# A change to a kernel

A Trainium2 kernel in raw Bass. Each change is traced through the code before it is run; then its result is given, and at the end why.

## The inputs

From the reference program:

~~~python
kernel_name = 'mk_gnn_preln_d2_gnn_r32_069f83'
~~~

The reference program's inputs, by name, type and shape:

~~~text
x: float32 [3125, 256]
src: int32 [50000]
dst: int32 [50000]
edge_type_16: int32 [50000]
edge_weight1: float32 [50000, 1]
L0_gnn_W_pool: float32 [256, 256]
L0_gnn_b_pool: float32 [256]
L0_gnn_W_self: float32 [256, 256]
L0_gnn_b_self: float32 [256]
L0_gnn_W_neigh: float32 [256, 256]
L0_gnn_b_neigh: float32 [256]
L1_gnn_task_embedding: float32 [256]
L1_gnn_edge_emb: float32 [16, 256]
L1_gnn_msg_W: float32 [256, 256]
L1_gnn_msg_b: float32 [256]
L1_gnn_att_W1: float32 [1024, 256]
L1_gnn_att_b1: float32 [256]
L1_gnn_att_W2: float32 [256, 1]
L1_gnn_att_b2: float32 [1]
L1_gnn_edge_scale: float32 []
L1_gnn_ma_W1: float32 [256, 512]
L1_gnn_ma_b1: float32 [512]
L1_gnn_ma_W2: float32 [512, 512]
L1_gnn_ma_b2: float32 [512]
L1_gnn_up_W1: float32 [512, 256]
L1_gnn_up_b1: float32 [256]
L1_gnn_up_W2: float32 [256, 256]
L1_gnn_up_b2: float32 [256]
L1_gnn_ua_W1: float32 [256, 512]
L1_gnn_ua_b1: float32 [512]
L1_gnn_ua_W2: float32 [512, 512]
L1_gnn_ua_b2: float32 [512]
L1_gnn_ln_g: float32 [256]
L1_gnn_ln_b: float32 [256]
~~~

## The kernel

This version passes the check below. Parts that the changes do not touch are left out, as marked.

~~~python
import concourse.bass as bass
from concourse import mybir
from contextlib import ExitStack
from itertools import count
def gnn_two_layers(nc, A, out):
    fp32, bf16, i32 = mybir.dt.float32, mybir.dt.bfloat16, mybir.dt.int32
    ALU, ACT, AX = mybir.AluOpType, mybir.ActivationFunctionType, mybir.AxisListType
    P = 128
    N, D = A["x"].shape
    E = A["src"].shape[0]
    TY = A["L1_gnn_edge_emb"].shape[0]
    WIN = P - TY
    NT = -(-N // WIN)
    LAST = N - (NT - 1) * WIN
    GN = 4
    NG = NT // GN
    assert NG * GN == NT and D == 2 * P
    ROW = 512
# ... lines 19 to 23 left out
    AW = D + TY
    NB = ER * ROW // BLK
    SG = 4
# ... lines 27 to 35 left out
    GW = SG * P
    CH = -(-E // P)
# ... lines 38 to 45 left out
    hist_d = nc.dram_tensor("hist_d", [P * CH + 1, D], fp32, kind="Internal").ap()
# ... lines 47 to 54 left out
    pm_d = nc.dram_tensor("pm_d", [NT * WIN, 2 * D], fp32, kind="Internal").ap()
    hb_d = nc.dram_tensor("hb_d", [NT * WIN, D], fp32, kind="Internal").ap()
    def bc(ap2, m):
        p, n = ap2.shape
        return ap2.rearrange("p (a n) -> p a n", a=1).to_broadcast([p, m, n])
# ... lines 60 to 65 left out
    with top:
# ... lines 67 to 71 left out
        ident = sbt("ident", [P, P], fp32)
        iof = sbt("iof", [P, P], fp32)
        pcol = sbt("pcol", [P, 1], fp32)
# ... lines 75 to 78 left out
        up = sbt("up", [P, NT * D], fp32)
        cols = sbt("cols", [P, 20], fp32)
# ... lines 81 to 86 left out
        rpart = halves[0:TY, 0:3 * D]
# ... lines 88 to 90 left out
        def bank(b, n=1):
            return ps[:, b * 512:(b + n) * 512]
        mc = sbt("mc", [P, 2 * D], fp32)
        em = sbt("em", [TY, D], fp32)
# ... lines 95 to 111 left out
        with b1:
# ... lines 113 to 116 left out
            def sem(name):
                first_sems.append(nc.alloc_semaphore(name))
                return first_sems[-1]
# ... lines 120 to 205 left out
            def _(eng):
# ... lines 207 to 217 left out
                for i in range(NG + 2):
                    if i + 1 < NG:
                        root(i + 1)
                    if i < NG:
                        eng.wait_ge(nb_ready, i + 1)
                        for t in tiles(i):
                            ins = eng.activation(up[0:WIN, t * D:(t + 1) * D], x[:, t * D:(t + 1) * D], ACT.Relu,
                                                 scale=rs[:, t:t + 1], bias=nb[:, t:t + 1])
# ... lines 226 to 232 left out
                    if i >= 2:
# ... lines 234 to 237 left out
                        eng.activation(hpo[o % 2][:, :], hpb[o % 2][:, :], ACT.Relu).then_inc(hpo_ready, 1)
            @block.gpsimd
            def _(eng):
                eng.memset(ident[:, :], 0.0).then_inc(id_set, 1)
# ... lines 242 to 254 left out
            def _(eng):
# ... lines 256 to 262 left out
                for i in range(NG + 1):
                    if i < NG:
                        eng.wait_ge(h_ready, i + 1)
                        to = bank(2 * (i % 2), 2)
                        for k in range(GN):
                            for hf in range(2):
                                at = (i * GN + k) * D + hf * P
# ... lines 270 to 272 left out
                    if i >= 1:
# ... lines 274 to 279 left out
                        for k in range(GN):
                            for hf in range(2):
                                ins = eng.matmul(bank(4 + 2 * (o % 2), 2)[0:WIN, k * D:(k + 1) * D],
                                                 hT[o % 2][:, (k * 2 + hf) * WIN:(k * 2 + hf + 1) * WIN],
                                                 wpT[:, hf * D:(hf + 1) * D], start=hf == 0, stop=hf == 1)
                        ins.then_inc(mm_ready, 1)
            @block.vector
            def _(eng):
# ... lines 288 to 296 left out
                eng.tensor_copy(pcol[:, :], pc_i[:, :]).then_inc(io_read, 1)
                eng.wait_ge(io_read, 1)
                eng.tensor_scalar(tri[:, :], iof[0:WIN, 0:WIN], pcol[0:WIN, :], None, ALU.is_ge)
                eng.tensor_scalar(wrap[:, :], pcol[:, :], float(WIN), float(-WIN), ALU.is_ge, ALU.mult).then_inc(io_read, 1)
                eng.wait_ge(io_read, 2)
                eng.tensor_tensor(pcol[:, :], pcol[:, :], wrap[:, :], ALU.add).then_inc(io_read, 1)
# ... lines 303 to 313 left out
                def scales(i):
                    g = slice(i * GN, (i + 1) * GN)
# ... lines 316 to 318 left out
                    eng.scalar_tensor_tensor(out=nb[:, g], in0=mv3[:, g, 0], scalar=-1.0, in1=rs[:, g],
                                             op0=ALU.mult, op1=ALU.mult).then_inc(nb_ready, 1)
                stats(0)
                for i in range(NG + 2):
# ... lines 323 to 326 left out
                    if i >= 2:
# ... lines 328 to 333 left out
                        eng.tensor_tensor(hpb[o % 2][:, :].rearrange("p (k d) -> p k d", k=GN),
                                          bank(4 + 2 * (o % 2), 2)[0:WIN, :].rearrange("p (k d) -> p k d", k=GN),
                                          bc(bpool[:, :], GN), ALU.add).then_inc(evac, 1)
        def has(g):
            return 0 <= g < NGR
        def wait(eng, sem, n):
            if n > 0:
                eng.wait_ge(sem, n)
# ... lines 342 to 352 left out
        keep = acc[0:WIN, after_nt + D:after_nt + D + NT]
        end_i = acc[0:WIN, after_nt + D + NT:after_nt + D + 2 * NT].bitcast(i32)
        SMALL = [after_nt + D + 2 * NT]
# ... lines 356 to 361 stand in the diff
                return sbt(name, shape, dt, b2)
            def s2(name, shape, dt, n=2):
                return [sbt(f"{name}{r}", shape, dt, b2) for r in range(n)]
            second_sems = []
            def sem2(name):
                second_sems.append(nc.alloc_semaphore(name))
                return second_sems[-1]
# ... lines 369 to 391 left out
            tied = up[:, 2560:2560 + NT * WIN]
# ... lines 393 to 427 left out
            flds = acc[:, 0:FLD * GW]
            flds3 = flds[0:NGR, :].rearrange("p (f e) -> p f e", f=FLD)
            row_n, row_t = (acc[0:NGR, c:c + GW // 2].bitcast(bf16) for c in (5640, 5640 + GW // 2))
            v1 = s("v1", [P, 8], fp32)
            v3 = s("v3", [P, 2], fp32)
            c1 = s("c1", [P, 2], fp32)
            maw1, maw2, uaw1, uaw2 = (acc[:, a * D:b * D] for a, b in ((0, 4), (4, 12), (12, 16), (16, 24)))
            vw, taskB, c1B, embT = (up[:, a:b] for a, b in ((0, 512), (736, 768), (768, 800), (800, 832)))
# ... lines 436 to 441 stand in the diff
            stepped = sem2("stepped")
            saved = [sem2(f"saved{r}") for r in range(RINGH)]
            hot_made = sem2("hot_made")
# ... lines 445 to 485 left out
            gain_ready = sem2("gain_ready")
            rows_in = sem2("rows_in")
            late_in = sem2("late_in")
# ... lines 489 to 494 stand in the diff
            X0, XS = 6, 26
            X_PUT, X_MM, X_ADD = X0 + LATE, X0 + LATE + 2, X0 + 2 * LATE + 2
            B0, BS, RINGB = 72, 5, 6
# ... lines 498 to 512 left out
            def at(j, first, stride, n):
# ... lines 514 to 531 left out
            def _(eng):
# ... lines 533 to 537 left out
                for f, name in ((1, "dst"), (0, "src"), (2, "edge_type_16")):
                    to = nat_ii[:, f * ROW:(f + 1) * ROW]
                    eng.dma_start(to[0:main, :], A[name][0:main * ROW].rearrange("(p e) -> p e", e=ROW)).then_inc(edges_in, 16)
                    for r in range(main, ER):
                        n = min(ROW, E - r * ROW)
                        eng.dma_start(to[r:r + 1, 0:n], A[name][r * ROW:r * ROW + n].rearrange("(p e) -> p e", p=1)).then_inc(edges_in, 16)
                eng.wait_ge(link_set, 1)
                eng.dma_start(link_d.rearrange("(p o) -> p o", o=1), edge[:, 6:7]).then_inc(link_out, 16)
                eng.dma_start(hist_d[P * CH:P * CH + 1, :], zrow[:, :]).then_inc(link_out, 16)
# ... lines 547 to 550 left out
                for q in range(NHJ):
                    for j0, j1 in stores(q):
                        eng.wait_ge(stepped, j1)
                        eng.dma_start(hist_d[0:P * CH, :].rearrange("(p j) f -> p (j f)", p=P)[:, j0 * D:j1 * D],
# ... lines 555 to 588 left out
                    if q == 24:
# ... lines 590 to 592 left out
                        eng.dma_start(ab1, prow(A["L1_gnn_att_b1"], TY)).then_inc(rows_in, 16)
# ... lines 594 to 605 left out
            def _(eng):
# ... lines 607 to 609 left out
                for q in range(NGJ):
                    if q >= RINGG:
                        eng.wait_ge(stepped, (q - RINGG + 1) * GJ)
                    for j in range(q * GJ, min(CH, (q + 1) * GJ)):
                        eng.indirect_dma_start(row_at(j), None, hp_d[:, :],
                                               bass.IndirectOffsetOnAxis(ap=chain_src[:, j:j + 1], axis=0)).then_inc(got[q % RINGG], 16)
# ... lines 616 to 618 left out
                    if q == 33:
                        eng.wait_ge(want_in, 32)
                        eng.wait_ge(blk_out, 32)
                        for c in range(RC):
                            eng.indirect_dma_start(recs[:, c * FLD * BLK:(c + 1) * FLD * BLK], None, blocks_d[:, :],
                                                   bass.IndirectOffsetOnAxis(ap=want[:, c:c + 1], axis=0)).then_inc(recs_in, 16)
                for r in range(RINGH):
# ... lines 626 to 631 stand in the diff
                    eng.wait_ge(vec_ready, n + 1)
                    for f in range(4):
                        ins = eng.activation(v1[:, n * 4 + f:n * 4 + f + 1], bank(4 + n)[:, f:f + 1], ACT.Gelu, bias=b1s[:, f:f + 1])
                    ins.then_inc(vec_taken, 1)
                def second_layer(n, b2s):
                    eng.wait_ge(vec_ready, 3 + n)
                    for f in range(4):
                        ins = eng.activation(v2[:, n * 4 + f:n * 4 + f + 1], bank(6 + n)[:, f:f + 1], ACT.Identity, bias=b2s[:, f:f + 1])
# ... lines 640 to 642 left out
                for j in range(CH):
# ... lines 644 to 646 left out
                    eng.activation(row_at(j), row_at(j), ACT.Copy, scale=chain_w[:, j:j + 1]).then_inc(gw_ready, 1)
# ... lines 648 to 651 left out
                    i = at(j, X_PUT, XS, NG)
# ... lines 653 to 667 left out
            def _(eng):
                eng.wait_ge(w_in, 32)
                for n in range(2):
                    for kin in range(2):
                        for o in range(2):
                            ins = eng.transpose(bank(n)[:, kin * D + o * P:kin * D + o * P + P],
                                                wraw[:, ((n + 1) * 2 + o) * D + kin * P:((n + 1) * 2 + o) * D + kin * P + P], ident[:, :])
                    ins.then_inc(wT_ps, 1)
                def turn_h(i):
                    if i >= 1:
                        eng.wait_ge(hT_ready, i)
                    for k in range(GN):
                        for hf in range(2):
                            c = (i * GN + k) * D + hf * P
                            ins = eng.transpose(bank(4, 2)[:, k * 256 + hf * WIN:k * 256 + (hf + 1) * WIN],
                                                up[0:WIN, c:c + P], ident[0:WIN, 0:WIN])
                    ins.then_inc(t_ready, 1)
                def self_product(i):
# ... lines 686 to 690 left out
                    for k in range(GN):
                        for hf in range(2):
                            ins = eng.matmul(bank(6, 2)[0:WIN, k * D:(k + 1) * D],
                                             hT[i % 2][:, (k * 2 + hf) * WIN:(k * 2 + hf + 1) * WIN],
                                             wsT[:, hf * D:(hf + 1) * D], start=hf == 0, stop=hf == 1)
# ... lines 696 to 715 left out
                def turn_weights():
# ... lines 717 to 723 left out
                    ins.then_inc(tps, 1)
                def type_rows():
# ... lines 726 to 732 left out
                    ins.then_inc(tps, 1)
                def message_weights():
# ... lines 735 to 739 left out
                    ins.then_inc(tps, 1)
# ... lines 741 to 744 left out
                    ins.then_inc(tps, 1)
                def type_messages():
# ... lines 747 to 752 left out
                    ins.then_inc(tps, 1)
# ... lines 754 to 808 left out
            def _(eng):
# ... lines 810 to 829 left out
                eng.tensor_scalar(edge[:, 6:7], edge[:, 5:6], -1.0, NEG, ALU.add, ALU.mult).then_inc(link_set, 1)
# ... lines 831 to 886 left out
                def slots(part):
# ... lines 888 to 911 left out
                    if part == 3:
                        for k in range(SG):
                            ins = eng.scalar_tensor_tensor(out=junk[0:NGR, 256 + k * (NT + 1):256 + (k + 1) * (NT + 1)], in0=iof[0:NGR, 0:NT + 1],
                                                           scalar=wf[:, k:k + 1], in1=fb[:, :], op0=ALU.is_equal, op1=ALU.mult,
                                                           accum_out=sb0[:, k:k + 1])
                        eng.tensor_scalar(w0[:, :], wf[:, :], float(WIN), None, ALU.mult)
                        eng.tensor_scalar(w_i[:, :], wf[:, :], float(NT - 1), None, ALU.min)
                        after(eng.tensor_tensor(cp[:, :], jf[:, :], cp[:, :], ALU.subtract))
                        after(eng.scalar_tensor_tensor(out=sb0[:, :], in0=cp[:, :], scalar=float(RB), in1=sb0[:, :],
                                                       op0=ALU.mult, op1=ALU.add))
# ... lines 922 to 940 left out
                def take_field(f):
# ... lines 942 to 945 left out
                    else:
                        at = {2: 0, 1: 1}[f]
                        eng.tensor_copy(edgef4[:, :, at, :], src).then_inc(cols_taken, 1)
                def batch(q):
# ... lines 950 to 952 left out
                    jj = slice(q * BJ, q * BJ + n)
                    eng.tensor_tensor(node_hot[r][:, 0:n * WIN].rearrange("p (k c) -> p k c", k=n), bc(iop[:, 0:WIN], n),
                                      bi(low[:, jj], WIN), ALU.is_equal)
                    eng.tensor_tensor(win_hot[r][:, 0:n * NT].rearrange("p (k c) -> p k c", k=n), bc(iop[:, 0:NT], n),
                                      bi(quo[:, jj], NT), ALU.is_equal).then_inc(hot_made, 1)
                def weights(part):
                    if part == 0:
                        eng.wait_ge(tps, 1)
                        eng.wait_ge(task_in, 16 * 11)
                        for k in range(2):
                            eng.tensor_copy(taskB[:, k * TY:(k + 1) * TY], task[:, k:k + 1].to_broadcast([P, TY]))
                        eng.tensor_copy(msgwT, bank(1))
                        eng.tensor_copy(embT, bank(3)[:, 0:2 * TY]).then_inc(tv, 2)
                    if part == 1:
                        eng.wait_ge(gain_ready, 2)
                        after(eng.tensor_scalar(gain[:, :], gain[:, :], 0.5, 1.0, ALU.mult, ALU.add))
                        eng.tensor_tensor(v3[:, :], gain[:, 0:2], gain[:, 2:4], ALU.mult)
                        ins = eng.tensor_tensor(c1[:, :], msgb, gain[:, 0:2], ALU.mult)
                        after(ins)
                        after(eng.tensor_tensor(c1[:, :], c1[:, :], v2[:, 2:4], ALU.add))
                        after(eng.tensor_tensor(c1[:, :], c1[:, :], gain[:, 2:4], ALU.mult))
                        for k in range(2):
                            ins = eng.tensor_copy(c1B[:, k * TY:(k + 1) * TY], c1[:, k:k + 1].to_broadcast([P, TY]))
                        for k in range(2):
                            ins = eng.tensor_scalar(vw[:, k * D:(k + 1) * D], upw1[:, (2 + k) * D:(3 + k) * D], v3[:, k:k + 1], None, ALU.mult)
                        ins.then_inc(tv, 1)
                    if part == 2:
                        eng.wait_ge(rows_in, 16)
                        eng.wait_ge(tps, 2)
                        after(eng.tensor_tensor(rsb, bank(3)[0:TY, 0:D], ab1, ALU.add))
                        after(eng.tensor_copy(rpart[:, 0:D], rsb))
                        after(eng.tensor_tensor(rres, rsb, rpart[:, 0:D], ALU.subtract))
                    if part == 3:
                        after(eng.tensor_copy(rpart[:, D:2 * D], rres))
                        after(eng.tensor_tensor(rres2, rres, rpart[:, D:2 * D], ALU.subtract))
                        after(eng.tensor_copy(rpart[:, 2 * D:3 * D], rres2))
                    if part == 4:
                        eng.wait_ge(tps, 4)
                        eng.tensor_tensor(c2[:, :], bank(6)[:, 0:2], c2[:, :], ALU.add)
# ... lines 992 to 998 stand in the diff
                    after(eng.tensor_scalar(tied_w[:, :], iof[:, 0:NT], edge[:, 9:10], edge[:, 8:9], ALU.is_equal, ALU.mult))
                def ends(part):
                    if part == 0:
                        eng.wait_ge(hot_used, NBJ)
                        eng.tensor_copy(cnt_n[:, :], bank(2)[0:WIN, 0:NT]).then_inc(cnt_taken, 1)
                    if part == 1:
                        eng.wait_ge(ends_in, 1)
                        eng.tensor_scalar(keep, bank(3)[0:WIN, 0:NT], -1.0, NEG, ALU.add, ALU.mult)
# ... lines 1007 to 1010 left out
                    if part == 2:
                        eng.tensor_scalar(end_z[:, :], cnt_n[:, :], 0.0, None, ALU.is_equal)
                        after(eng.tensor_scalar(end_t[:, :], end_f[:, :], -1.0, float(P * CH + 1), ALU.mult, ALU.add))
                        after(eng.tensor_tensor(end_t[:, :], end_t[:, :], end_z[:, :], ALU.mult))
                        after(eng.scalar_tensor_tensor(out=end_f[:, :], in0=end_f[:, :], scalar=-1.0, in1=end_t[:, :],
                                                       op0=ALU.add, op1=ALU.add))
                        eng.tensor_copy(end_i, end_f[:, :]).then_inc(ends_out, 1)
                set_pads()
                for j in range(CH):
# ... lines 1020 to 1028 left out
                    i = at(j, X_ADD, XS, NG)
# ... lines 1030 to 1049 left out
                    q = at(j, B0, BS, NBJ)
# ... lines 1051 to 1056 left out
                    t = at(j, J_LAST, 1, NT)
                    if t is not None:
                        ins = eng.tensor_scalar(tied[:, t * WIN:(t + 1) * WIN], tied_b[:, :], tied_w[:, t:t + 1], None, ALU.mult)
# ... lines 1060 to 1062 left out
                for hf in range(2):
                    o = hf * (P + 1)
                    eng.tensor_tensor_scan(run[:, o + 1:o + P + 1], link[:, :], bank(4)[:, hf * P:(hf + 1) * P], -NEG,
# ... lines 1066 to 1071 left out
        qw3 = qw[:, :].rearrange("p (w c) -> p w c", w=NT)
# ... lines 1073 to 1075 left out
        with b34:
            def s(name, shape, dt):
                return sbt(name, shape, dt, b34)
            def sem(name):
                return b34.enter_context(nc.semaphore(name))
            RING = 6
            LAG = 3
            KG = 2
            gbuf = s("gbuf", [P, (RING - 1) * SG * SW], fp32)
            gath = [gbuf[:, r * SG * SW:(r + 1) * SG * SW] for r in range(RING - 1)] + [attw[:, :]]
            pm = [gbuf[0:WIN, r * GN * 2 * D:(r + 1) * GN * 2 * D] for r in range(2)]
            h, hb, ngb = ([gbuf[0:WIN, (4 + 2 * n + r) * GN * D:(5 + 2 * n + r) * GN * D] for r in range(2)] for n in range(3))
            placed = s("placed", [P, 3 * SG * WIN], fp32)
            place = [placed[:, r * SG * WIN:(r + 1) * SG * WIN] for r in range(3)]
            qr = placed[0:WIN, 0:GN * D]
            qr3 = qr.rearrange("p (k d) -> p k d", k=GN)
# ... lines 1092 to 1102 stand in the diff
            n_put = sem("n_put")
            types_in = sem("types_in")
            consts_in = sem("consts_in")
            n_ready = sem("n_ready")
# ... lines 1107 to 1118 left out
            pm_a = sem("pm_a")
            pm_v = sem("pm_v")
            pm_out = [sem(f"pm_out{r}") for r in range(2)]
# ... lines 1122 to 1124 left out
            q_mid = sem("q_mid")
            q_low = sem("q_low")
            x_biased = sem("x_biased")
            acc_zero = sem("acc_zero")
# ... lines 1129 to 1134 stand in the diff
            logit_ready = sem("logit_ready")
            delta_ready = sem("delta_ready")
            ew_ready = sem("ew_ready")
            match_ready = sem("match_ready")
# ... lines 1139 to 1148 left out
            def pair_cols(p):
                return up[:, p * 2 * ACW0:(p + 1) * 2 * ACW0].rearrange("p (k h n) -> p k h n", k=2, h=2)
            def slots_in(g):
# ... lines 1152 to 1176 stand in the diff
                        eng.wait_ge(hot_ready, g - KG)
                    cols_n = (min(g + KG, NGR) - g) * GW
                    key_r = key[n % 2][:, 0:cols_n]
                    eng.dma_start(key_r[0:WIN, :], prow(node_row_d[g * GW:g * GW + cols_n], WIN)).then_inc(key_in[n % 2], 16)
                    eng.dma_start(key_r[WIN:P, :], prow(type_row_d[g * GW:g * GW + cols_n], TY)).then_inc(key_in[n % 2], 16)
                eng.wait_ge(types_in, 16)
                eng.wait_ge(consts_in, 48)
# ... lines 1184 to 1215 stand in the diff
                biases(NG - 1)
                eng.wait_ge(n_ready, NG)
                eng.wait_ge(hb_ready, NG)
                eng.wait_ge(x_biased, NG)
                eng.memset(acc[0:WIN, :], 0.0).then_inc(acc_zero, 1)
                eng.wait_ge(n_turned, NG)
                eng.wait_ge(t_ready, NG)
                put_all(eng)
                for g in range(NGR):
# ... lines 1225 to 1228 left out
                    for k in range(slots_in(g)):
                        eng.indirect_dma_start(gath3(g % RING)[:, k, 0:2 * D], None, pm_d[:, :],
                                               bass.IndirectOffsetOnAxis(ap=srcs[:, g * SG + k:g * SG + k + 1], axis=0))\
                           .then_inc(got[g % RING], 16)
            @block.tensor
            def _(eng):
# ... lines 1235 to 1241 left out
                def turn_n(i):
                    eng.wait_ge(merged, i + 1)
                    if i >= 1:
                        eng.wait_ge(n_put, i)
# ... lines 1246 to 1252 stand in the diff
                    for k in range(GN):
                        for hf in range(2):
                            at = (i * GN + k) * ACW0 + hf * WIN
                            ins = eng.matmul(bank(0, 2)[0:WIN, k * D:(k + 1) * D], acc[:, at:at + WIN],
                                             wn[:, hf * D:(hf + 1) * D], start=hf == 0, stop=hf == 1)
                    ins.then_inc(n_ready, 1)
                def turn_h(i):
                    eng.wait_ge(h_ready, i + 1)
                    if i >= 1:
                        eng.wait_ge(pm_a, 2 * i)
                        eng.wait_ge(pm_v, 2 * i)
                    for k in range(GN):
                        for hf in range(2):
                            ins = eng.transpose(bank(4, 2)[:, k * 256 + hf * WIN:k * 256 + (hf + 1) * WIN],
                                                h[i % 2][:, k * D + hf * P:k * D + hf * P + P], ident[0:WIN, 0:WIN])
                    ins.then_inc(t_ready, 1)
                def messages(i):
                    eng.wait_ge(hT_ready, i + 1)
                    for k in range(GN):
                        at = (i * GN + k) * ACW0
                        for half, w in enumerate((attw[:, 0:2 * D], mc[:, :])):
                            for hf in range(2):
                                ins = eng.matmul(bank(4 + k)[0:WIN, half * D:(half + 1) * D], up[:, at + hf * WIN:at + (hf + 1) * WIN],
                                                 w[:, hf * D:(hf + 1) * D], start=hf == 0, stop=hf == 1)
                        ins.then_inc(pm_ready, 1)
                def keys_q(i):
                    if i >= 2:
                        eng.wait_ge(q_res, i - 1)
                    for k in range(GN):
                        at = (i * GN + k) * ACW0
                        for hf in range(2):
                            ins = eng.matmul(bank(2 * (i % 2), 2)[0:WIN, k * D:(k + 1) * D], up[:, at + hf * WIN:at + (hf + 1) * WIN],
                                             attw[:, (2 + hf) * D:(3 + hf) * D], start=hf == 0, stop=hf == 1)
# ... lines 1286 to 1302 left out
                eng.wait_ge(pm_a, 2 * NG)
                eng.wait_ge(pm_v, 2 * NG)
                def edge_step(g, r, n):
                    if has(g):
                        w = windows(eng, g)
                        wait(eng, gelu_ready, (g - 1) * 2)
                        if pair_of(g - 1) is not None:
                            eng.wait_ge(u_out, pair_of(g - 1) + 1)
                        eng.wait_ge(hot_ready, g + 1)
                        eng.wait_ge(got[r], n * (16 * SG) + 16 * slots_in(g))
                        for k in range(slots_in(g)):
                            to = bank(2 * (g % 2), 2)[:, k * D:(k + 1) * D]
                            for part in range(3):
                                eng.matmul(to, hot[g % 2][:, k * P:(k + 1) * P],
                                           qw[:, bass.ds(w[k] * (3 * D) + part * D, D)], start=part == 0, stop=False)
                            ins = eng.matmul(to, ident[:, :], gath3(r)[:, k, 0:D], start=False, stop=True)
# ... lines 1319 to 1323 left out
                    if p is not None:
                        eng.wait_ge(gelu_ready, g * 2)
                        for f in range(2):
                            to = bank(2 * ((g + 1) % 2))[:, f * ACW0:(f + 1) * ACW0]
                            for hf in range(2):
                                ins = eng.matmul(to, upw1[:, hf * D + f * P:hf * D + (f + 1) * P],
                                                 pair_cols(p)[:, :, hf, :], start=hf == 0, stop=hf == 1)
                        ins.then_inc(u_ready, 1)
                    if has(g - 2):
                        q = (g - 2) % RING
                        eng.wait_ge(place_ready, g - 1)
                        for k in range(slots_in(g - 2)):
                            wait(eng, summed, (g - 3) * SG + k + 1)
# ... lines 1337 to 1340 left out
            def _(eng):
                def put_n(i):
                    eng.wait_ge(n_turned, i + 1)
                    eng.activation(acc[:, i * GN * ACW0:(i + 1) * GN * ACW0].rearrange("p (k c) -> p k c", k=GN),
                                   bank(2, 2).rearrange("p (k c) -> p k c", k=GN)[:, :, 0:ACW0], ACT.Copy).then_inc(n_put, 1)
                def rows_h(i):
# ... lines 1347 to 1350 left out
                    for k in range(GN):
                        t = i * GN + k
                        ins = eng.activation(h[i % 2][:, k * D:(k + 1) * D], x[:, t * D:(t + 1) * D], ACT.Relu,
                                             scale=rs[:, t:t + 1], bias=nb[:, t:t + 1])
                    ins.then_inc(h_ready, 1)
                def take(i, k):
                    if k == 0 and i >= 2:
                        eng.wait_ge(pm_out[i % 2], 16 * (i // 2))
                    eng.wait_ge(pm_ready, GN * i + k + 1)
                    eng.activation(pm[i % 2][:, k * 2 * D:(k + 1) * 2 * D], bank(4 + k)[0:WIN, :], ACT.Copy).then_inc(pm_a, 1)
# ... lines 1361 to 1369 left out
                for i in range(NG + 1):
                    if i < NG:
                        eng.wait_ge(q_ready, i + 1)
                        eng.activation(qw3[0:WIN, i * GN:(i + 1) * GN, 0:D], rows_by_k(bank(2 * (i % 2), 2)[0:WIN, :]), ACT.Copy)\
                           .then_inc(q_hi, 1)
# ... lines 1375 to 1382 stand in the diff
                            eng.activation(gath3(r)[:, 2 * half:2 * half + 2, 0:D],
                                           bank(2 * (g % 2) + half).rearrange("p (k d) -> p k d", k=2), ACT.Gelu)\
                               .then_inc(gelu_ready, 1)
                    p = pair_of(g)
                    if p is not None:
                        eng.wait_ge(u_ready, p + 1)
                        for f in range(2):
                            from_f = bank(2 * ((g + 1) % 2))[:, f * ACW0:(f + 1) * ACW0]
                            ins = eng.activation(pair_cols(p)[:, :, f, :], from_f.rearrange("p (k n) -> p k n", k=2),
                                                 ACT.Identity, bias=c2[:, f:f + 1])
                        ins.then_inc(u_out, 1)
                    if has(g - 1):
                        q = (g - 1) % 3
                        eng.wait_ge(logit_ready, g)
                        eng.activation(logit[q][:, :], logit[q][:, :], ACT.Tanh, bias=b2c[:, :]).then_inc(delta_ready, 1)
                        eng.wait_ge(delta_ready, g)
                        eng.activation(logit[q][:, :], logit[q][:, :], ACT.Identity, scale=esc[:, :], bias=onec).then_inc(ew_ready, 1)
                        eng.wait_ge(ew_ready, g)
                        eng.wait_ge(match_ready, g)
                        for k in range(slots_in(g - 1)):
                            at = place[q][:, k * WIN:(k + 1) * WIN]
                            ins = eng.activation(at, at, ACT.Copy, scale=logit[q][:, k:k + 1])
                        ins.then_inc(place_ready, 1)
                over_groups(edge_step, RING, 1)
# ... lines 1407 to 1418 stand in the diff
                def rows_x(i):
                    eng.wait_ge(n_ready, i + 1)
                    xg = x[:, i * GN * D:(i + 1) * GN * D]
# ... lines 1422 to 1431 left out
                    g = slice(i * GN, (i + 1) * GN)
                    eng.tensor_scalar(ve[:, g], mv3[:, g, 1], 1e-5, None, ALU.add).then_inc(var_ready, 1)
                def shifts(i):
                    g = slice(i * GN, (i + 1) * GN)
                    eng.wait_ge(rs_ready, i + 1)
                    eng.scalar_tensor_tensor(out=nb[:, g], in0=mv3[:, g, 0], scalar=-1.0, in1=rs[:, g],
                                             op0=ALU.mult, op1=ALU.mult).then_inc(nb_ready, 1)
                def take(i, k):
                    if k == 1 and i >= 2:
                        eng.wait_ge(pm_out[i % 2], 16 * (i // 2))
                    eng.wait_ge(pm_ready, GN * i + k + 1)
                    eng.tensor_copy(pm[i % 2][:, k * 2 * D:(k + 1) * 2 * D], bank(4 + k)[0:WIN, :]).then_inc(pm_v, 1)
# ... lines 1444 to 1447 left out
                for i in range(NG):
                    eng.wait_ge(t_ready, i + 1)
                    eng.tensor_copy(up[:, i * GN * ACW0:(i + 1) * GN * ACW0].rearrange("p (k c) -> p k c", k=GN),
# ... lines 1451 to 1459 left out
                for i in range(NG):
                    win = slice(i * GN, (i + 1) * GN)
                    wait(eng, q_low, i)
                    eng.wait_ge(q_hi, i + 1)
                    eng.tensor_tensor(qr3, rows_by_k(bank(2 * (i % 2), 2)[0:WIN, :]), qw3[0:WIN, win, 0:D], ALU.subtract).then_inc(q_res, 1)
                    eng.wait_ge(q_mid, i + 1)
                    eng.tensor_tensor(qw3[0:WIN, win, 2 * D:3 * D], qr3, qw3[0:WIN, win, D:2 * D], ALU.subtract).then_inc(q_low, 1)
# ... lines 1467 to 1477 stand in the diff
                        for k in range(slots_in(g - LAG)):
                            to = acc[0:WIN, bass.ds(w[k] * AW, AW)]
                            eng.wait_ge(sums_ready, (g - LAG) * SG + k + 1)
                            wait(eng, summed, (g - LAG) * SG + k)
                            eng.tensor_tensor(to, bank(4 + k)[0:WIN, 0:AW], to, ALU.add).then_inc(summed, 1)
                    if has(g):
                        e0 = g * (2 * SG)
# ... lines 1485 to 1492 stand in the diff
                                eng.wait_ge(gelu_ready, g * 2 + k // 2 + 1)
                            zk = gath3(r)[:, k, 0:D]
                            ins = eng.tensor_tensor_reduce(zk, zk, w2b[:, :], 1.0, 0.0, ALU.mult, ALU.add, logit[r % 3][:, k:k + 1])
# ... lines 1496 to 1498 left out
        with b5:
# ... lines 1500 to 1503 left out
            def sem(name):
                return b5.enter_context(nc.semaphore(name))
# ... lines 1506 to 1509 left out
            tt = s2("tt", [TY, GW4], fp32)
# ... lines 1511 to 1562 left out
            def _(eng):
                for i in range(NG):
                    g = slice(i * GN, (i + 1) * GN)
# ... lines 1566 to 1568 left out
            def _(eng):
                def turn_types(i):
# ... lines 1571 to 1573 left out
                    for k in range(GN):
                        at = (i * GN + k) * AW + D
# ... lines 1576 to 1578 left out
                def update(i):
# ... lines 1580 to 1582 left out
                    for f in range(2):
                        to = bank(2 + f)
                        eng.matmul(to[:, 0:GW4], em[:, f * P:(f + 1) * P], tt[i % 2][:, :], start=True, stop=False)
                        for k in range(GN):
                            at = (i * GN + k) * AW + f * P
# ... lines 1588 to 1609 left out
            def _(eng):
# ... lines 1611 to 1619 left out
                def take_types(i):
# ... lines 1621 to 1623 left out
                    eng.activation(tt[i % 2][:, :], bank(i % 2)[0:TY, 0:GW4], ACT.Copy).then_inc(tt_out, 1)
# ... lines 1625 to 1648 left out
            def _(eng):
# ... lines 1650 to 1682 left out
                def shifts(i):
                    g = slice(i * GN, (i + 1) * GN)
                    eng.wait_ge(rs_ready, i + 1)
                    eng.scalar_tensor_tensor(out=nb[:, g], in0=mv3[:, g, 0], scalar=-1.0, in1=rs[:, g],
                                             op0=ALU.mult, op1=ALU.mult).then_inc(nb_ready, 1)
                def put(i):
                    for n, (k0, k1) in enumerate(parts[i]):
# ... lines 1690 to 1692 left out
                        eng.tensor_tensor(y3, y3, bc(lng[:, :], k1 - k0), ALU.mult).then_inc(gained, 1)
# ... lines 1694 to 1726 left out
~~~

## The check

Each version is built for the chip and then run in the instruction-level simulator with its race detector on. The run must end, and the outputs must be finite and agree with the reference within bounds. A version can fail by a data race, a semaphore race, a deadlock, NaN or inf, wrong values, a read of memory that it has not written, or a refusal by the build. The simulator fills memory that was never written with NaN and refuses most reads of bytes that still belong to an earlier tile.

## Change 1, to the kernel above

~~~diff
--- before.py
+++ after.py
@@ -356,6 +356,13 @@
         for cols_of in (D, D, NT * 6, NT * 2, NT, NT, NT):
             SMALL.append(SMALL[-1] + cols_of)
         assert SMALL[-1] <= NT * AW and SMALL[0] <= 13 * ROW
+        def first_rows(i):
+            return up[0:WIN, i * GN * D:(i + 1) * GN * D]
+        def node_rows(eng, i, to):
+            for k in range(GN):
+                t = i * GN + k
+                eng.indirect_dma_start(to[:, k * D:(k + 1) * D], None, hist_d[:, :],
+                                       bass.IndirectOffsetOnAxis(ap=end_i[:, t:t + 1], axis=0)).then_inc(ngot[i % 2], 16)
         b2 = ExitStack()
         with b2:
             def s(name, shape, dt):
@@ -436,6 +443,7 @@
             ab1, emb, rsb, rres = (up[0:TY, a:a + D] for a in (1024, 1280, 1536, 1792))
             rres2 = up[0:TY, 2048:2304]
             msgw, msgwT = (up[:, a * D:b * D] for a, b in ((24, 26), (26, 28)))
+            ngot = [sem2(f"ngot{r}") for r in range(2)]
             prep = sem2("prep")
             got = [sem2(f"got{r}") for r in range(RINGG)]
             gw_ready = sem2("gw_ready")
@@ -489,6 +497,7 @@
             attw_in = sem2("attw_in")
             tps = sem2("tps")
             tv = sem2("tv")
+            em_taken = sem2("em_taken")
             T_TASK, T_EMB, T_VW, T_MC = range(1, 5)
             block = b2.enter_context(nc.Block())
             LATE = 22
@@ -626,6 +635,10 @@
                     eng.wait_ge(saved[r], 16 * sum(len(stores(q)) for q in range(r, NHJ, RINGH)))
                 eng.wait_ge(link_out, 32)
                 eng.wait_ge(ends_out, 1)
+                eng.wait_ge(tps, 5)
+                eng.wait_ge(em_taken, 1)
+                for i in range(2):
+                    node_rows(eng, i, first_rows(i))
             @block.scalar
             def _(eng):
                 def first_layer(n, b1s):
@@ -992,7 +1005,7 @@
                         eng.tensor_copy(mc[:, :], bank(7)).then_inc(tv, 1)
                     if part == 5:
                         eng.wait_ge(tps, 5)
-                        eng.tensor_copy(em[:, :], bank(5)[0:TY, 0:D])
+                        eng.tensor_copy(em[:, :], bank(5)[0:TY, 0:D]).then_inc(em_taken, 1)
                 def tie():
                     first = slice(0, 1)
                     eng.tensor_scalar(tied_b[:, :], iof[:, 0:WIN], low[:, first], None, ALU.is_equal)
@@ -1092,11 +1105,10 @@
             key = [wn[:, :].bitcast(bf16), s("key", [P, KG * GW], bf16)[:, :]]
             hot = [halves[:, 0:GW], halves[:, GW:2 * GW]]
             logit = [s(f"logit{r}", [P, SG], fp32) for r in range(3)]
-            onec = cols[:, 0:1]
+            onec, minus_p = cols[:, 0:1], cols[:, 1:2]
             upb2, lnb, st, mv, ve, rs, nb = (acc[0:WIN, a:b] for a, b in zip(SMALL[:-1], SMALL[1:]))
             st3 = st.rearrange("p (t c) -> p t c", t=NT)
             mv3 = mv.rearrange("p (t c) -> p t c", t=NT)
-            ngot = [sem(f"ngot{r}") for r in range(2)]
             chosen = sem("chosen")
             merged = sem("merged")
             n_turned = sem("n_turned")
@@ -1129,6 +1141,7 @@
             one_set = sem("one_set")
             got = [sem(f"got1_{r}") for r in range(RING)]
             key_in = [sem(f"key_in{r}") for r in range(2)]
+            apart = sem("apart")
             hot_ready = sem("hot_ready")
             z_ready = sem("z_ready")
             gelu_ready = sem("gelu_ready")
@@ -1152,25 +1165,34 @@
                 return min(SG, USED - g * SG)
             def gath3(r):
                 return gath[r].rearrange("p (k c) -> p k c", k=SG)
+            def node_rows_of(i):
+                return first_rows(i) if i < 2 else ngb[i % 2]
             def rows_by_k(t):
                 return t.rearrange("p (k d) -> p k d", k=GN)
+            def pm_parts(i):
+                return [(0, GN)] if i < NG - 1 else [(0, GN // 2), (GN // 2, GN)]
             def put_all(eng):
                 for r in range(2):
                     eng.wait_ge(hb_out[r], 16 * len(range(r, NG, 2)))
-                    eng.wait_ge(pm_out[r], 16 * len(range(r, NG, 2)))
+                    eng.wait_ge(pm_out[r], 16 * sum(len(pm_parts(i)) for i in range(r, NG, 2)))
             @block.sync
             def _(eng):
+                eng.wait_ge(ngot[1], 16 * GN)
                 eng.dma_start(upb2, prow(A["L1_gnn_up_b2"], WIN)).then_inc(consts_in, 16)
                 eng.dma_start(lnb, prow(A["L1_gnn_ln_b"], WIN)).then_inc(consts_in, 16)
                 eng.dma_start(lng[:, :], prow(A["L1_gnn_ln_g"], WIN)).then_inc(consts_in, 16)
-                eng.dma_start(qw3[WIN:P, :, :], bc(rpart, NT)).then_inc(types_in, 16)
                 for i in range(NG):
                     rows = slice(i * GN * WIN, (i + 1) * GN * WIN)
                     eng.wait_ge(hb_ready, i + 1)
                     eng.dma_start(hb_d[rows, :].rearrange("(k p) d -> p k d", p=WIN), rows_by_k(hb[i % 2])).then_inc(hb_out[i % 2], 16)
-                    eng.wait_ge(pm_a, 2 * (i + 1))
-                    eng.wait_ge(pm_v, 2 * (i + 1))
-                    eng.dma_start(pm_d[rows, :].rearrange("(k p) d -> p k d", p=WIN), rows_by_k(pm[i % 2])).then_inc(pm_out[i % 2], 16)
+                    for k0, k1 in pm_parts(i):
+                        eng.wait_ge(pm_a, 2 * i + k1 // 2)
+                        eng.wait_ge(pm_v, 2 * i + k1 // 2)
+                        rows = slice((i * GN + k0) * WIN, (i * GN + k1) * WIN)
+                        eng.dma_start(pm_d[rows, :].rearrange("(k p) d -> p k d", p=WIN), rows_by_k(pm[i % 2])[:, k0:k1, :])\
+                           .then_inc(pm_out[i % 2], 16)
+                    if i == 3:
+                        eng.dma_start(qw3[WIN:P, :, :], bc(rpart, NT)).then_inc(types_in, 16)
                 eng.wait_ge(n_ready, NG)
                 for n, g in enumerate(range(0, NGR, KG)):
                     if n >= 2:
@@ -1184,32 +1206,26 @@
                 put_all(eng)
             @block.gpsimd
             def _(eng):
-                def node_rows(i):
-                    if i >= 2:
-                        eng.wait_ge(n_turned, i - 1)
-                    for k in range(GN):
-                        t = i * GN + k
-                        eng.indirect_dma_start(ngb[i % 2][:, k * D:(k + 1) * D], None, hist_d[:, :],
-                                               bass.IndirectOffsetOnAxis(ap=end_i[:, t:t + 1], axis=0)).then_inc(ngot[i % 2], 16)
                 def root(i):
                     g = slice(i * GN, (i + 1) * GN)
                     eng.wait_ge(var_ready, i + 1)
                     eng.tensor_tensor(rs[:, g], ve[:, g], power[:, 0:GN], ALU.pow).then_inc(rs_ready, 1)
                 def biases(i):
+                    if i == 0:
+                        eng.wait_ge(consts_in, 48)
                     if i >= 2:
                         eng.wait_ge(hb_out[i % 2], 16 * (i // 2))
                     eng.wait_ge(h_ready, i + 1)
                     eng.tensor_tensor(rows_by_k(hb[i % 2]), rows_by_k(h[i % 2]), bc(upb2, GN), ALU.add).then_inc(hb_ready, 1)
                     xg = x3[:, i * GN:(i + 1) * GN, :]
                     eng.tensor_tensor(xg, xg, bc(lnb, GN), ALU.add).then_inc(x_biased, 1)
-                node_rows(0)
-                node_rows(1)
                 eng.memset(power[:, :], -0.5).then_inc(power_set, 1)
                 eng.wait_ge(power_set, 1)
-                eng.wait_ge(consts_in, 48)
                 for i in range(NG):
                     if i + 2 < NG:
-                        node_rows(i + 2)
+                        if i >= 2:
+                            eng.wait_ge(n_turned, i + 1)
+                        node_rows(eng, i + 2, ngb[i % 2])
                     root(i)
                     if i >= 1:
                         biases(i - 1)
@@ -1246,7 +1262,7 @@
                     for k in range(GN):
                         for hf in range(2):
                             ins = eng.transpose(bank(2, 2)[:, k * 256 + hf * WIN:k * 256 + (hf + 1) * WIN],
-                                                ngb[i % 2][:, k * D + hf * P:k * D + hf * P + P], ident[0:WIN, 0:WIN])
+                                                node_rows_of(i)[:, k * D + hf * P:k * D + hf * P + P], ident[0:WIN, 0:WIN])
                     ins.then_inc(n_turned, 1)
                 def neigh(i):
                     eng.wait_ge(n_put, i + 1)
@@ -1375,8 +1391,19 @@
                     if i >= 1:
                         eng.wait_ge(q_res, i)
                         eng.activation(qw3[0:WIN, (i - 1) * GN:i * GN, D:2 * D], qr3, ACT.Copy).then_inc(q_mid, 1)
-                eng.wait_ge(one_set, 1)
+                eng.wait_ge(one_set, 2)
+                eng.wait_ge(types_in, 16)
+                def match_keys(g):
+                    n, at = g // KG, g % KG * GW
+                    eng.wait_ge(key_in[n % 2], (n // 2 + 1) * 32)
+                    wait(eng, gelu_ready, (g - 1) * 2)
+                    eng.activation(hot[g % 2], key[n % 2][:, at:at + GW], ACT.Abs, bias=minus_p).then_inc(apart, 1)
+                    eng.wait_ge(apart, g + 1)
+                    eng.activation(hot[g % 2], hot[g % 2], ACT.Relu, scale=-1.0, bias=onec).then_inc(hot_ready, 1)
+                match_keys(0)
                 def edge_step(g, r, n):
+                    if has(g + 1):
+                        match_keys(g + 1)
                     if has(g):
                         for half in range(2):
                             eng.wait_ge(z_ready, g * 2 + half + 1)
@@ -1407,12 +1434,13 @@
             @block.vector
             def _(eng):
                 eng.memset(onec, 1.0).then_inc(one_set, 1)
+                eng.tensor_scalar(minus_p, pcol[:, 0:1], -1.0, None, ALU.mult).then_inc(one_set, 1)
                 def merge(i):
                     eng.wait_ge(ngot[i % 2], (i // 2 + 1) * (16 * GN))
                     eng.wait_ge(chosen, i + 1)
                     for k in range(GN):
                         t = i * GN + k
-                        nk = ngb[i % 2][:, k * D:(k + 1) * D]
+                        nk = node_rows_of(i)[:, k * D:(k + 1) * D]
                         ins = eng.scalar_tensor_tensor(out=nk, in0=bank(0, 2)[0:WIN, k * D:(k + 1) * D],
                                                        scalar=keep[:, t:t + 1], in1=nk, op0=ALU.add, op1=ALU.max)
                     ins.then_inc(merged, 1)
@@ -1467,11 +1495,6 @@
                 eng.wait_ge(q_low, NG)
                 eng.wait_ge(types_in, 16)
                 eng.wait_ge(acc_zero, 1)
-                def match_keys(g):
-                    n, at = g // KG, g % KG * GW
-                    eng.wait_ge(key_in[n % 2], (n // 2 + 1) * 32)
-                    eng.tensor_scalar(hot[g % 2], key[n % 2][:, at:at + GW], pcol[:, 0:1], None, ALU.is_equal).then_inc(hot_ready, 1)
-                match_keys(0)
                 def edge_step(g, r, n):
                     if has(g - LAG):
                         w = windows(eng, g - LAG)
@@ -1485,8 +1508,6 @@
                         eng.tensor_tensor(gath3(r)[:, :, 2 * D:SW], bc(iof[:, 0:TY], SG), bi(edgef[:, e0:e0 + SG], TY), ALU.is_equal)
                         eng.tensor_tensor(place[r % 3][:, :].rearrange("p (k t) -> p k t", k=SG), bc(iof[:, 0:WIN], SG),
                                           bi(edgef[:, e0 + SG:e0 + 2 * SG], WIN), ALU.is_equal).then_inc(match_ready, 1)
-                    if has(g + 1):
-                        match_keys(g + 1)
                     if has(g):
                         for k in range(slots_in(g)):
                             if k % 2 == 0:
~~~

### Trace

1. Inventory, in diff order.
- `first_rows(i)` names `up[0:WIN, i*1024:(i+1)*1024]`. `node_rows` issues GN = 4 indirect DMAs, each adding 16 to `ngot[i % 2]`.
- `ngot` moves to the second block's `sem2`. `em_taken` is new.
- The second block's gpsimd gains waits on `tps` 5 and `em_taken` 1, then `node_rows` for 0 and 1. The `em` copy increments `em_taken`.
- `minus_p` is `cols[:, 1:2]`. `apart` is new. Groups 0 and 1 use `first_rows`, later ones `ngb`.
- The last `pm` store splits in two. Sync first waits on `ngot[1]` 64. The `types_in` load moves after `i == 3`.
- Gpsimd's `node_rows(i+2)` waits on `n_turned` only for `i >= 2`. The `consts_in` wait moves into `biases(0)`.
- `match_keys` moves from vector to scalar as Abs then Relu.

2. What do the early gathers overwrite? They write `up` columns 0 to 2047 on WIN partitions. `vw` (0:512), `taskB`, `c1B`, `embT` and `ab1` to `rres` (1024 to 2047) lie there. `rres2` begins at 2048 and `tied` at 2560, both outside. Tensor reads are covered by `eng.wait_ge(tps, 5)` if the five counts are the five printed groups. Vector's `rres` accesses in parts 2 and 3 go through `after`. The copy carrying `em_taken` is part 5, whose call order is left out. On an ordinary part order these bytes are free.

3. Are the gather sources ready? `saved`, `link_out` 32 and `ends_out` 1 are waited for before the calls, covering `hist_d` and `end_i`. `end_i` lies in `acc`, which is zeroed only after `n_ready` NG, and that follows the merges. The sources hold.

4. Can scalar's `match_keys` overwrite something live? `hot[0]` is `halves[:, 0:512]` and `rpart` is `halves[0:TY, 0:768]`, source of the `qw3` DMA. Scalar has `eng.wait_ge(types_in, 16)` before `match_keys(0)`. For g = 2, `hot[0]` was read by group 0's matmuls; `wait(eng, gelu_ready, 2)` needs both gelus of group 0, hence its products. For g = 5 the wait is 8, covering groups 0 to 3. At step g, `match_keys(g+1)` needs 2g, reached in step g-1, so scalar does not block itself.

5. Key ring: sync at n = 2, g = 4 waits on `hot_ready` 2, so groups 0 and 1 have been read; at g = 8 it waits on 6, covering 4 and 5. `hot_ready` rises on the Relu, which follows `apart` g+1, so the Abs read of `key` is finished. Values: |key - p| is 0 on a match and at least 1 for other integers, so relu(1 - d) gives 1 or 0, the same as `is_equal`. Both operands are in SBUF, and the scale and bias forms are legal for ScalarE. `one_set` 2 covers `onec` and `minus_p`. Some other users of `cols` column 1 are left out.

6. Split stores: for i < NG-1, k1//2 = 2 gives 2i+2 as before. For the last i, the halves wait on 2i+1 and 2i+2; k = 0 is scalar's, k = 1 vector's, so the first half is complete. `take` waits on 16*(i//2), before any split store of that parity, and `put_all` sums the parts. `msgwT` reaches column 7168 of `up`, so NT >= 28 and NG >= 7: `i == 3` occurs. These counts agree.

7. Does the shortened `n_turned` wait keep `ngb` safe? Old `node_rows(i+2)` waited for `n_turned` i+1; the new one does too, but only from i = 2. At i = 2 it overwrites `ngb[0]`, holding group 2, after `n_turned` 3. At i = 0 and 1 it fills an unused `ngb`, since groups 0 and 1 live in `up`. The bytes are therefore safe, and the dependency cycle is no wider than before.

8. Is the counter also safe? Ending block two, gpsimd issues `node_rows(0)`: four DMAs adding 64 to `ngot[0]`, with no wait on them. In the next block gpsimd does the `power` memset, waits on `power_set` 1 and at i = 0 issues `node_rows(2)`: four more DMAs on the same `ngot[0]`, total 128. Vector's `merge(0)` runs `eng.wait_ge(ngot[0], 64)`. Unless the boundary between the blocks waits for the first set, both sets can be in flight, and 64 can then be made of some engines' increments from group 2 and only part of group 0's. The removed `n_turned` 1 wait used to order the second set after `merge(0)`.

9. Does anything else close that gap? Sync's `eng.wait_ge(ngot[1], 16 * GN)` holds only sync, and concerns the other parity. `consts_in` 48 would have tied gpsimd to that wait, yet it now sits in `biases(0)`, called at i = 1 after `root(0)`. Both sets come from one SWDGE queue, but the Trainium skill's DMA page says two DMAs in flight sharing one semaphore can satisfy a wait before the earlier has landed, and that one queue does not order completion. The printed waits on `saved` and in `put_all` show the completion of sync's DMAs handled explicitly; no explicit wait on `ngot` is printed at the end of gpsimd's part of block two. The suspicion stands.

10. Same question for `ngot[1]`: `node_rows(3)` is issued at i = 1 after `root(0)`, which needs `var_ready` 1 and so `merge(0)`. Whether `merge(1)` precedes that on vector is left out. Unless that boundary waits for the first set, sync's 64 can likewise be exposed. Also, `ngot` now sits in `second_sems`, and no printed line frees or clears that list, so nothing is built on it.

11. Weighing: the copied operands, key ring and split stores hold. The first fault met is likely `ngot[0]` at 64, which increments of `node_rows(0)` and `node_rows(2)` can both meet unless the boundary between the blocks waits for the first set. A stale read of `up` by `merge(0)` would be its consequence. The forecast is a semaphore race; the main doubt is whether the simulator counts one gpsimd queue's completions, or the block boundary, as ordering.

Verdict before the run: it fails with a semaphore race (chance of passing: 30 in 100).

### Result

The version failed with a data race.

~~~text
RaceCondition: Single-core race (core 0)
WRITE(gbuf) without proper synchronization with prior op READ(gbuf) that updates pm_out1 to 48, but this WRITE only waited on pm_out1 >= 32. The prior op is SDMA packets on HWDGE queue of SP (qSPDynamicHW) engines 0,1,2,3,4,5,6,7,8,9,10,11,12,13,14,15 (#141 on engine 0).
Prior Instruction I-4960 :  SP DMACopy wait:S[pm_v]>=12 out=[dt.float32@pm_d_set+1146880:[[512, 112], [57344, 4], [1, 512]]] in=[dt.float32@gbuf_set+2048:[[10560, 112], [512, 4], [1, 512]]] queue=qSPDynamicHW mode=Copy oob_is_err=True cce_op=AluOpType.bypass single_packet=False ant_dge_precooked=True  update:S[pm_out1]+=16
Current Instruction I-20306 : DVE TensorTensor wait:S[acc_zero]>=1 out=[dt.float32@gbuf_set+512:[[10560, 128], [528, 4], [1, 16]]] in=[dt.float32@iof_set:[[128, 128], [0, 4], [1, 16]], dt.float32@edgef_set:[[856, 128], [1, 4], [0, 16]]] op=AluOpType.is_equal 
~~~

## Trying a fix

Prior DMACopy: SP's `pm_d` store for i = 5 (`pm_v` 12), reading `pm[1]` at `gbuf` 2048 to 4095; `pm_out1` reaches 48 on completion. Vector's 32 comes from `take(5, 1)`, covering stores 1 and 3. Current TensorTensor: `gath3(0)[:, :, 2 * D:SW]`, columns 512 + 528k; its last run is 2096 to 2111. `acc_zero` precedes Pool's `put_all`. Formerly vector's `match_keys(0)` awaited `key_in`, whose later packets on SP's rings followed those reads; moving it to scalar removed that order. Earlier runs overlap `pm[0]` too. Vector therefore needs `put_all` before group 0; later groups follow the gathers behind Pool's. Step 8's wait on `n_turned` 1 is another dropped order; as a caution, Pool can await each parity's first 64 before adding more.

~~~diff
--- before.py
+++ after.py
@@ -1226,4 +1226,6 @@
                         if i >= 2:
                             eng.wait_ge(n_turned, i + 1)
+                        else:
+                            eng.wait_ge(ngot[i % 2], 16 * GN)
                         node_rows(eng, i + 2, ngb[i % 2])
                     root(i)
@@ -1496,4 +1498,5 @@
                 eng.wait_ge(types_in, 16)
                 eng.wait_ge(acc_zero, 1)
+                put_all(eng)
                 def edge_step(g, r, n):
                     if has(g - LAG):
~~~

Vector now holds the full `pm_out` and `hb_out` totals before its first `gbuf` tail write, for both parities and both halves of the split store. All its `take` calls come earlier, so no cycle forms. The `ngot` waits need only gathers already issued, and put the later increments after the counted ones. The remaining risk is another order that vector's `key_in` wait carried, or a hazard in left-out lines about `cols` or `up`. Chance of passing: 83 in 100.

The patched version passed the check.

The run confirms that `put_all(eng)` cures the fault; the patched version was not run on a chip. Its `hb_out` waits order more than group 0's write needs. The forecast that all `take` calls come earlier rests on left-out lines. The `ngot` hunk leaves the early gathers in place, and no message named `ngot`.

## Why change 1 failed

The deciding rule comes from the check's message and the code: an engine's write over bytes that an SP DMA is still reading needs a wait that covers that read, directly or through other ordered work. Before the change the cover was indirect. By the ordering within one ring, a later packet's write comes after an earlier packet's read, so the key loads protected the bytes on the engines that they used.

A chip could be harmed too: nothing orders the write after the DMA read, so `pm_d` may receive one-hots.

The trace in hindsight. Steps 4 and 5 examined `match_keys` only as new scalar code: `hot` reuse and deadlock, then the key ring, values and operands. They never listed what vector lost with the removed `eng.wait_ge(key_in[n % 2], (n // 2 + 1) * 32)`. Step 6 recounted `pm_out` for the storing side and closed with "These counts agree", without asking who next writes `gbuf`. The printed lines `pm = [gbuf[0:WIN, ...` and `gath = [gbuf[:, ...`, set beside vector's first write in `edge_step` after `acc_zero`, show the overlap. Step 11 named `ngot[0]` as the first fault met, so the forecast of a semaphore race missed the data race on `gbuf`.

Steps 8 and 9 correctly found that the wait on `n_turned` 1 is gone and that two sets of gathers can share `ngot[0]`. The failing run did not report this. The patched version makes gpsimd wait for each parity's first 64, so the later increments are ordered after the counted ones. Its pass does not show whether the check would have objected without that wait. On a chip the concern is real unless the boundary between the blocks waits for the first set, which is not printed: the DMA page warns about DMAs in flight sharing a semaphore.

To carry over. When code moves to another engine, list each wait the old engine loses, and check its next accesses to shared or aliased buffers against the work still outstanding there, DMA reads included. A wait on a later DMA of the same queue may have been the only protection.
